# A change to a kernel

A Trainium2 kernel in raw Bass. Each change is traced through the code before it is run; then its result is given, and at the end why.

## The inputs

From the reference program:

~~~python
kernel_name = 'mk_lm_tower_d1_tok_ids256_r4_24edc1'
~~~

The reference program's inputs, by name, type and shape:

~~~text
x: int32 [64, 128]
fside_BS_t: float32 [64, 128]
L0_tok_weight: float32 [64, 256]
L0_attn_Wq: float32 [64, 512]
L0_attn_Wk: float32 [64, 512]
L0_attn_Wv: float32 [64, 512]
L0_attn_Wo: float32 [512, 64]
L0_ffn_router_w1: float32 [64, 32]
L0_ffn_router_b1: float32 [32]
L0_ffn_router_w2: float32 [32, 6]
L0_ffn_router_b2: float32 [6]
L0_ffn_expert_w1: float32 [6, 64, 64]
L0_ffn_expert_b1: float32 [6, 64]
L0_ffn_expert_w2: float32 [6, 64, 64]
L0_ffn_expert_b2: float32 [6, 64]
L0_ffn_expert_w3: float32 [6, 64, 64]
L0_ffn_expert_b3: float32 [6, 64]
~~~

## The kernel

This version passes the check below. Parts that the changes do not touch are left out, as marked.

~~~python
from contextlib import ExitStack
import concourse.bass as bass
from concourse import mybir
F32 = mybir.dt.float32
F32R = mybir.dt.float32r
BF16 = mybir.dt.bfloat16
I32 = mybir.dt.int32
ALU = mybir.AluOpType
ACT = mybir.ActivationFunctionType
AX = mybir.AxisListType
P = 128
D = 64
HEADS = 8
NV = 256
VK = NV // P
NB = 64
S = 128
E = 6
PAIRS = E // 2
EPS = 1e-5
SCALE = float(D) ** 0.5
CG = 8
NG = NV // CG
FB = 16
NF = D // FB
UG = 8
UNITS = NF * NG // UG
UPF = NG // UG
GS_RING, G2_RING, BD_RING = 3, 4, 3
UH = UG // 2
NC = 16
BH = NB // 2
BEHIND = 5
FIRST = 16
PARTS = ((0, 0, NB), (1, 0, NB), (2, 0, FIRST), (2, FIRST, NB))
HEAD_ORDER = (0, 2, 4, 6, 1, 3, 5, 7)
T_BANKS = (2, 3, 4, 0)
BANK_ORDER = (0, 2, 1, 3)
QT = 4
TB = 8
STEPS = NB // TB
TOK = TB * S
HT = TOK // 2
RT = 15
LAG = 1
Z = 3
GROWS = 2 * Z * Z * E
RING = 4
H_RING = 6
C_ID, C_IOTA, C_MASK, C_SEL, C_BM, C_TIE, C_CA, C_CB, C_END = (
    0, 128, 130, 138, 156, 161, 197, 197 + NC, 197 + 2 * NC)
A_BITS, B_BITS = 0x33, 0xCC
def home(r, m):
    return 4 * (m // 2) + 2 * r + m % 2
def build(nc, x_flat, x_t, consts, tab, wk, wqt, wvt, wo, rw1, rb1, rw2, rb2,
          w1, b1, w2, b2, w3, b3, out):
    vo_dram = nc.dram_tensor("vo_scratch", (NV, HEADS, D), F32, kind="Internal").ap()
    parts_dram = nc.dram_tensor("parts_scratch", (RING, Z * E, TOK), BF16, kind="Internal").ap()
    gate_dram = nc.dram_tensor("gate_scratch", (RING, E, TOK), F32, kind="Internal").ap()
    ids_dram = nc.dram_tensor("ids_scratch", (1, NB * S), BF16, kind="Internal").ap()
    with ExitStack() as ctx:
        def sem(name):
            return ctx.enter_context(nc.semaphore(name))
        def sb(name, shape, dt=F32, where=ctx):
            return where.enter_context(nc.sbuf_tensor(name, shape, dt))
        PS = ctx.enter_context(nc.psum_tensor("PS", [P, 8, 512], F32))
        cst = sb("cst", [P, C_END])
        ident = cst[:, C_ID:C_ID + P]
# ... lines 69 to 79 left out
        W3s = sb("W3s", [P, PAIRS, D])
        BB = sb("BB", [GROWS, 2, D], BF16)
# ... lines 82 to 84 left out
        A = sb("A", [P, NG // 2, NV], F32, att)
        VOr = sb("VOr", [P, NG // 2, D], F32, att)
        BD = [sb(f"BD{i}", [P, UH, QT, FB], F32, att) for i in range(BD_RING)]
# ... lines 88 to 109 left out
        WVO = sb("WVO", [P, HEADS, D], F32, setup)
        VOs = sb("VOs", [P, VK, HEADS * D], F32, setup)
        kT = sb("kT", [P, 4, NV], F32, setup)
        TS = sb("TS", [P, NG, CG, HEADS], F32, setup)
# ... lines 114 to 118 left out
        OH = [sb(f"OH{i}", [P, VK, TOK], BF16) for i in range(2)]
        rem_s = [sb(f"rem_s{i}", [P, VK, TB, FB]) for i in range(2)]
        H2 = [sb(f"H2{i}", [P, TB, D]) for i in range(H_RING)]
        xc = sb("xc", [P, TB, D])
        sq = sb("sq", [P, TB, D + 1])
        nrm = sb("nrm", [P, TB // 2, 2, D])
        st = sb("st", [P, 4, TB])
        X2 = [sb(f"X2{i}", [P, HT]) for i in range(RING)]
        RH = sb("RH", [P, TOK // 4])
        lg = sb("lg", [P, TB, E])
        lead, beats = sb("lead", [P, TB, E, E]), sb("beats", [P, TB, E, E])
        rank = sb("rank", [P, TB, E])
        ex, second, g1, both = (sb(n, [P, TB, E]) for n in ("ex", "second", "g1", "both"))
        gate = sb("gate", [P, D])
        rt = sb("rt", [P, 8, TB])
        GT = [sb(f"GT{i}", [TB * E, P]) for i in range(2)]
        WB = [sb(f"WB{i}", [P, PAIRS, TOK]) for i in range(RING)]
        GR = sb("GR", [TB * E, P])
        GZ = [sb(f"GZ{i}", [TB * E, Z, P], BF16) for i in range(2)]
        GP = [sb(f"GP{i}", [GROWS, HT], BF16) for i in range(RING)]
        H1 = [sb(f"H1{q}", [P, TOK]) for q in range(PAIRS)]
        H2g = [sb(f"H2g{q}", [P, TOK]) for q in range(PAIRS)]
        OT = sb("OT", [P, HT])
        Y = [sb(f"Y{i}", [P, TB, D]) for i in range(2)]
        ld_tab, ld_c, ld_x, ld_k, ld_q, ld_v, ld_o = (sem(n) for n in (
            "ld_tab", "ld_c", "ld_x", "ld_k", "ld_q", "ld_v", "ld_o"))
        ld_r, ld_w1, ld_b, ld_w2, ld_w3 = (sem(n) for n in ("ld_r", "ld_w1", "ld_b", "ld_w2", "ld_w3"))
        ln0, ln0_pool, const_ready, nT_ps, nT_sb, x_bits = (sem(n) for n in (
            "ln0", "ln0_pool", "const_ready", "nT_ps", "nT_sb", "x_bits"))
        ld_ids, ids_ok, ids_st = sem("ld_ids"), sem("ids_ok"), sem("ids_st")
        k_ps, k_act, k_dve, t_ps, t_act, t_dve = (sem(n) for n in ("k_ps", "k_act", "k_dve", "t_ps", "t_act", "t_dve"))
        wvo_ps, wvo_act, wvo_dve, vo_ps, vo_sb = (sem(n) for n in ("wvo_ps", "wvo_act", "wvo_dve", "vo_ps", "vo_sb"))
        vo_st, vo_ld = [sem(f"vo_st{k}") for k in range(VK)], [sem(f"vo_ld{k}") for k in range(VK)]
        oh_ready, cnt_ps, cnt_sb, cnt_ld = sem("oh_ready"), sem("cnt_ps"), sem("cnt_sb"), sem("cnt_ld")
        lg_ps, a_ready = sem("lg_ps"), sem("a_ready")
        bias_ps, sel_dve, bias_dve = sem("bias_ps"), sem("sel_dve"), sem("bias_dve")
        bd_ready, g_ps, gs_act, gs_dve = (sem(n) for n in ("bd_ready", "g_ps", "gs_act", "gs_dve"))
        sent = [[sem(f"sent{i}{j}") for j in range(4)] for i in range(GS_RING)]
        o_ps, o_sb, ot_ps, h_tab = (sem(n) for n in ("o_ps", "o_sb", "ot_ps", "h_tab"))
        x_ld = [sem(f"x_ld{i}") for i in range(2)]
        oh_b, h_ps, h_sb = sem("oh_b"), sem("h_ps"), sem("h_sb")
        rem_ok, mid_ok, lo_ok = (sem(n) for n in ("rem_ok", "mid_ok", "lo_ok"))
        cut_dve, cut_act, cut_pool = (sem(n) for n in ("cut_dve", "cut_act", "cut_pool"))
        ln_dve, ln_act, ln_pool = sem("ln_dve"), sem("ln_act"), sem("ln_pool")
        x_ps, x_sb, rh_ps, rh_sb = (sem(n) for n in ("x_ps", "x_sb", "rh_ps", "rh_sb"))
        nrm_half, turn_half = sem("nrm_half"), sem("turn_half")
        rl_ps, rt_dve, ex_act, gate_ready, gt_ps, gt_sb = (sem(n) for n in (
            "rl_ps", "rt_dve", "ex_act", "gate_ready", "gt_ps", "gt_sb"))
        gate_st = [sem(f"gate_st{i}") for i in range(2)]
        wb_ld = [[sem(f"wb_ld{i}{q}") for q in range(PAIRS)] for i in range(RING)]
        gp_ld = [sem(f"gp_ld{i}") for i in range(RING)]
        parts_ok, parts_st = sem("parts_ok"), [sem(f"parts_st{i}") for i in range(2)]
        lower_done = sem("lower_done")
        over_ps, over_sb = sem("over_ps"), sem("over_sb")
        l1_ps, h1_sb, l2_ps, h2_sb, l3_ps, ot_sb, y_ps, y_sb = (sem(n) for n in (
            "l1_ps", "h1_sb", "l2_ps", "h2_sb", "l3_ps", "ot_sb", "y_ps", "y_sb"))
        y_st = [sem(f"y_st{i}") for i in range(2)]
        B_G, B_LG, B_O, B_OT = 0, 4, 4, 6
        B_H, B_X, B_L1, B_L2, B_Y = 0, 1, 3, 5, 7
        C_RL = TOK // 4
        def x_load(eng, i):
            eng.dma_start(xb[i % 2][:], ids_dram[:, i * TOK:(i + 1) * TOK].broadcast_to([P, TOK]))\
               .then_inc(x_ld[i % 2], 16)
        def send_unit(eng, n):
            half = n // 2
            if half == 2 and n % 2 == 0:
                eng.wait_ge(lg_ps, UPF)
            if half == 3 and n % 2 == 0:
                eng.wait_ge(cnt_ps, 1)
            if half >= G2_RING and n % 2 == 0:
                if half % 2 == 0:
                    eng.wait_ge(lower_done, (half - G2_RING) // 2 + 1)
                else:
                    eng.wait_ge(o_ps, 4 * ((half - G2_RING) // 2 + 1))
            for m in BANK_ORDER:
                eng.wait_ge(gs_dve if m >= 2 else gs_act, 2 * n + m % 2 + 1)
                first = home(n % 2, m)
                eng.dma_start(G2[half % G2_RING][first::8, :, :],
                              Gs[n % GS_RING][:, m, :]).then_inc(sent[n % GS_RING][m], 16)
        def bank_sent(eng, n, m):
            eng.wait_ge(sent[n % GS_RING][m], 16 * (n // GS_RING + 1))
        def wb_count(s, q):
            return 32 * (s // RING + 1 - (s % RING == 0 and q == 0))
        def part_of(tab, i):
            return tab[:, :, i * TB:(i + 1) * TB, :].rearrange("p k b f -> p k (b f)")
        def upper(ap):
            return ap.bitcast(BF16).rearrange("p k b (f two) -> p k b f two", two=2)[:, :, :, :, 1]
        def last_of(ap, i):
            return ap[:, :, i * TB:(i + 1) * TB, (NF - 1) * FB:]
        def l2_bank(s, q):
            return B_L1 if (s, q) == (STEPS - 1, PAIRS - 1) else B_L2
        def two_banks(b):
            return PS[:, b:b + 2, :].rearrange("p b n -> p (b n)")
        def place(n):
            return (4 * ((n - BEHIND) // 4), (n - BEHIND) % 4) if n >= BEHIND else (0, -1)
        def part_of_table(ap, p, k):
            q, b0, b1 = PARTS[p]
            return ap[:, k, b0:b1, q * FB:(q + 1) * FB]
        def o_bank(m):
            return B_O + m % 2 if m < 4 * NF - 2 else B_G + m % 2
        def over(ap, n):
            return ap.unsqueeze(2).broadcast_to([ap.shape[0], ap.shape[1], n])
        def head_pair(ap, b):
            h = HEAD_ORDER[2 * b]
            return ap[:, :, :, h:h + 3:2].rearrange("p g c h -> p h g c")
        block = ctx.enter_context(nc.Block())
        @block.sync
        def _(sp):
            sp.dma_start(table[:], tab.rearrange("(k p) d -> p k d", p=P)).then_inc(ld_tab, 16)
            sp.dma_start(cst[:], consts).then_inc(ld_c, 16)
            sp.dma_start(wk_s[:], wk.rearrange("p (q m) -> p q m", m=P)).then_inc(ld_k, 16)
            sp.dma_start(wqt_s[:], wqt.rearrange("(q p) d -> p q d", p=P)).then_inc(ld_q, 16)
            sp.dma_start(R1[:], rw1).then_inc(ld_r, 16)
# ... lines 232 to 235 left out
            sp.dma_start(ids_dram.rearrange("o (b s) -> (o b) s", s=S), ids_b[:]).then_inc(ids_st, 16)
            sp.dma_start(W3s[:], w3.rearrange("(q p) o -> p q o", p=P)).then_inc(ld_w3, 16)
            for k in range(VK):
                sp.wait_ge(vo_sb, k + 1)
# ... lines 240 to 256 left out
            x_load(sp, 3)
            def result_out(s):
                sp.wait_ge(y_sb, s + 1)
                sp.dma_start(out[s * TB:(s + 1) * TB].rearrange("t p f -> p t f"), Y[s % 2][:]).then_inc(y_st[s % 2], 16)
            for i in range(STEPS + LAG):
                if i + 4 < STEPS:
                    sp.wait_ge(oh_b, VK * (i + 3))
                    x_load(sp, i + 4)
                if i >= 3:
                    result_out(i - 3)
                if i < STEPS:
                    sp.wait_ge(gt_sb, i + 1)
                    if i >= RING:
                        for q in range(PAIRS):
                            if wb_count(i - RING, q):
                                sp.wait_ge(wb_ld[i % RING][q], wb_count(i - RING, q))
                    sp.dma_start(gate_dram[i % RING].rearrange("e (t k) -> (e t) k", k=S),
                                 GT[i % 2][:]).then_inc(gate_st[i % 2], 16)
                    sp.wait_ge(parts_ok, 4 * (i + 1))
                    if i >= RING:
                        sp.wait_ge(gp_ld[i % RING], 32 * (i // RING))
                    sp.dma_start(parts_dram[i % RING].rearrange("(z e) (t k) -> (e t) z k", z=Z, k=S),
                                 GZ[i % 2][:]).then_inc(parts_st[i % 2], 16)
                    sp.wait_ge(gate_st[i % 2], 16 * (i // 2 + 1))
                    if i >= RING:
                        sp.wait_ge(h2_sb, PAIRS * (i - RING + 1))
                    for q in range(i == 0, PAIRS):
                        for e in range(2):
                            src = gate_dram[i % RING][2 * q + e:2 * q + e + 1].broadcast_to([D, TOK])
                            sp.dma_start(WB[i % RING][e * D:(e + 1) * D, q, :], src).then_inc(wb_ld[i % RING][q], 16)
                    sp.wait_ge(parts_st[i % 2], 16 * (i // 2 + 1))
                    if i >= RING:
                        sp.wait_ge(l3_ps, PAIRS * (i - RING + 1))
                    for u in range(2):
                        src = parts_dram[i % RING][:, u * HT:(u + 1) * HT]
                        sp.dma_start(GP[i % RING][u * Z * Z * E:(u + 1) * Z * Z * E, :],
                                     src.unsqueeze(0).broadcast_to([Z, Z * E, HT])).then_inc(gp_ld[i % RING], 16)
            for s in range(STEPS - 2, STEPS):
                result_out(s)
            for i in range(2):
                sp.wait_ge(y_st[i], 16 * (STEPS // 2))
        @block.gpsimd
        def _(pool):
            pool.memset(mhalf[:], -0.5).then_inc(const_ready, 1)
            pool.memset(sq0[:, :, D:], EPS).then_inc(const_ready, 1)
            pool.wait_ge(ln0, 4)
            pool.wait_ge(const_ready, 2)
            pool.tensor_tensor(lnt[:, 3, :], lnt[:, 1, :], mhalf[:, 0:VK], ALU.pow).then_inc(ln0_pool, 1)
            for u in range(2):
                pool.dma_start(W2s[u * D:(u + 1) * D].rearrange("h q e f -> h (q e) f"),
                               w2.rearrange("e h f -> h e f")).then_inc(ld_w2, 16)
            for n in range(UNITS):
                send_unit(pool, n)
            pool.wait_ge(o_ps, NF * 4)
            pool.wait_ge(h_tab, NF * 4 * VK)
            def cut(i):
                pool.tensor_tensor(rem_s[1][:], last_of(Htab[:], i), last_of(upper(Htab[:]), i), ALU.subtract)\
                    .then_inc(cut_pool, 1)
                pool.wait_ge(cut_pool, 3 * i - 2)
                pool.tensor_copy(last_of(Hmid[:], i), rem_s[1][:]).then_inc(cut_pool, 1)
                pool.wait_ge(cut_pool, 3 * i - 1)
                pool.tensor_tensor(last_of(Hlo[:], i), rem_s[1][:], last_of(Hmid[:], i), ALU.subtract)\
                    .then_inc(cut_pool, 1)
            def normalise(i):
                pool.wait_ge(ln_dve, 4 * i + 3)
                if i >= 3:
                    pool.wait_ge(parts_ok, 4 * (i - 1))
                else:
                    pool.wait_ge(cut_pool, (3, 9, 12)[i])
                pool.tensor_tensor(st[:, 3, :], st[:, 1, :], mhalf[:], ALU.pow).then_inc(ln_pool, 1)
            def gate_parts(i):
                n = 4 * i
                pool.wait_ge(gt_sb, i + 1)
                pool.wait_ge(ln_pool, min(i + 2, STEPS))
                pool.wait_ge(cut_pool, 3 * min(i + 3, STEPS - 1))
# ... lines 332 to 364 left out
        def _(act):
# ... lines 366 to 377 left out
            act.wait_ge(nT_ps, 1)
            act.activation(nT[:], PS[:, 6, 0:NV], ACT.Copy).then_inc(nT_sb, 1)
            for k in range(VK):
                act.wait_ge(vo_ps, k + 1)
                act.activation(VOs[:, k, :], PS[:, 6 + k, :], ACT.Copy).then_inc(vo_sb, 1)
            act.wait_ge(k_ps, 2)
            act.activation(kT[:, 1::2, :], PS[:, 1, :].rearrange("p (q c) -> p q c", c=NV), ACT.Copy).then_inc(k_act, 1)
            for b, n in ((0, 1), (1, 3)):
                act.wait_ge(t_ps, n)
# ... lines 387 to 389 left out
            def scores(r):
                act.wait_ge(lg_ps, r + 1)
                act.activation(A[:, r * UH:(r + 1) * UH, :].rearrange("p g a -> p (g a)"),
                               two_banks(B_LG + 2 * (r % 2)), ACT.Sigmoid, scale=SCALE).then_inc(a_ready, 1)
            def o_evac(m):
                act.wait_ge(o_ps, m + 1)
                if m >= 2:
                    act.wait_ge(ot_ps, m - 1)
                act.activation(O1[m % 2][:], PS[:, o_bank(m), :], ACT.Relu).then_inc(o_sb, 1)
            def middle(p, k):
                b0, b1 = PARTS[p][1:]
                act.wait_ge(rem_ok, VK * p + k + 1)
                act.activation(part_of_table(Hmid[:], p, k), rem[:, k, b0:b1], ACT.Copy).then_inc(mid_ok, 1)
            scores(0)
            scores(1)
            for n in range(UNITS):
                for j in (0, 1):
                    if n >= GS_RING:
                        bank_sent(act, n - GS_RING, j)
                    act.wait_ge(g_ps, QT * n + BANK_ORDER.index(j) + 1)
                    act.activation(Gs[n % GS_RING][:, j, :], PS[:, B_G + j, :], ACT.Copy).then_inc(gs_act, 1)
                if n + 2 < UPF:
                    scores(n + 2)
# ... lines 413 to 429 left out
            for k in range(VK):
                act.wait_ge(cut_dve, k + 1)
                act.activation(last_of(Hmid[:], 0)[:, k], rem_s[0][:, k], ACT.Copy).then_inc(cut_act, 1)
            def relu1(s, q):
                act.wait_ge(l1_ps, PAIRS * s + q + 1)
                if s >= 1:
                    act.wait_ge(l2_ps, PAIRS * (s - 1) + q + 1)
                for u in range(2):
                    ins = act.activation(H1[q][:, u * HT:(u + 1) * HT], PS[:, B_L1 + u, :], ACT.Relu,
                                         bias=b1_s[:, u, q:q + 1])
                ins.then_inc(h1_sb, 1)
            def take_h(i):
                act.wait_ge(h_ps, i + 1)
                if i >= H_RING:
                    act.wait_ge(y_sb, i - H_RING + 1)
                act.activation(H2[i % H_RING][:].rearrange("p t f -> p (t f)"), PS[:, B_H, :], ACT.Copy)\
                   .then_inc(h_sb, 1)
            def squares(i):
                act.wait_ge(ln_dve, 4 * i + 2)
                act.activation(sq[:, :, 0:D], xc[:], ACT.Square, scale=1.0 / SCALE).then_inc(ln_act, 1)
            def rows_out(i):
                act.wait_ge(x_ps, i + 1)
                if i >= RING:
                    act.wait_ge(l1_ps, PAIRS * (i - RING + 1))
                act.activation(X2[i % RING][:], PS[:, B_X + 1, :], ACT.Copy).then_inc(x_sb, 1)
            def hidden_out(i):
                act.wait_ge(rh_ps, i + 1)
                if i >= 1:
                    act.wait_ge(rl_ps, i)
                act.activation(RH[:].rearrange("p (u k) -> p u k", u=2), PS[:, B_X:B_X + 2, 0:S], ACT.Relu, bias=rb1_s[:, 0:1]).then_inc(rh_sb, 1)
            def gates_out(i):
                act.wait_ge(gt_ps, i + 1)
                if i >= 2:
                    act.wait_ge(gate_st[i % 2], 16 * (i // 2))
                    act.wait_ge(parts_ok, 4 * (i - 2) + 2)
                act.activation(GT[i % 2][:], PS[0:TB * E, B_H, 0:P], ACT.Copy).then_inc(gt_sb, 1)
            def first_pair_out(u):
                act.wait_ge(l2_ps, 1)
                act.activation(WB[0][:, 0, u * HT:(u + 1) * HT], PS[:, B_L2 + u, :], ACT.Copy).then_inc(over_sb, 1)
            act.wait_ge(ld_b, 48)
            act.wait_ge(ld_r, 64)
# ... lines 471 to 475 left out
            act.wait_ge(turn_half, 1)
            act.activation(X2[0][:, 0:HT // 2], PS[:, B_X + 1, 0:HT // 2], ACT.Copy)
            act.wait_ge(x_ps, 1)
            act.activation(X2[0][:, HT // 2:], PS[:, B_X, HT // 2:], ACT.Copy).then_inc(x_sb, 1)
            hidden_out(0)
            squares(1)
            relu1(0, 0)
            def weights(i, x):
                act.wait_ge(rt_dve, RT * i + (4, 11)[x])
                if x == 0:
                    act.activation(ex[:], ex[:], ACT.Exp).then_inc(ex_act, 1)
                else:
                    act.activation(rt[:, 5, :], rt[:, 4, :], ACT.Exp).then_inc(ex_act, 1)
            def layers_out(s):
                act.wait_ge(l3_ps, PAIRS * (s + 1))
                act.activation(OT[:], PS[:, B_Y, :], ACT.Copy).then_inc(ot_sb, 1)
            weights(0, 0)
            take_h(2)
# ... lines 494 to 509 left out
            squares(3)
            for i in range(2, STEPS + LAG):
                s = i - LAG
                if i < STEPS:
                    weights(i, 0)
                if i + 2 < STEPS:
                    take_h(i + 2)
                if 2 < i < STEPS - 1:
                    rows_out(i + 1)
                if i < STEPS:
                    weights(i, 1)
                relu1(s, 1)
                layers_out(s - 1)
                if i < STEPS:
                    gates_out(i)
                relu1(s, 2)
                if i == 2:
                    rows_out(3)
                if i + 2 < STEPS:
                    squares(i + 2)
                if i + 1 < STEPS:
                    hidden_out(i + 1)
                if s + 1 < STEPS:
                    relu1(s + 1, 0)
            layers_out(STEPS - 1)
        @block.tensor
        def _(pe):
            def warm(out, n):
                bits = mhalf[:].bitcast(BF16)[:, 1:2]
                for _ in range(n):
                    pe.matmul(out, bits.broadcast_to([P, P]), bits.broadcast_to([P, out.shape[-1]]), start=True, stop=True)
            pe.wait_ge(const_ready, 1)
            warm(PS[:, 0, :], 8)
            pe.wait_ge(ld_v, 16)
            pe.wait_ge(ld_o, 16)
            for h in range(HEADS):
                rows = slice(D * (h % 2), D * (h % 2) + D)
                for u in range(2):
                    ins = pe.matmul(PS[u * D:(u + 1) * D, 5 + 2 * (h % 2), h // 2 * D:(h // 2 + 1) * D],
                                    wvt_s[rows, h // 2, :], wo_s[rows, h // 2, :], start=True, stop=True,
                                    skip_group_check=True)
            ins.then_inc(wvo_ps, 1)
            pe.wait_ge(ld_c, 16)
            pe.wait_ge(ln0, 6)
            for k in range(VK):
                ins = pe.transpose(PS[:, 6, k * P:(k + 1) * P], nn0[:, k].rearrange("p u d -> p (u d)"), ident)
            ins.then_inc(nT_ps, 1)
            pe.wait_ge(nT_sb, 1)
            pe.wait_ge(wvo_act, 1)
            pe.wait_ge(wvo_dve, 1)
            for k in range(VK):
                rows = slice(D * k, D * k + D)
                pe.matmul(PS[:, 6 + k, :], nT[rows, k * P:(k + 1) * P], WVO[rows].rearrange("d h o -> d (h o)"),
                          start=True, stop=True).then_inc(vo_ps, 1)
            pe.wait_ge(ld_k, 16)
            for q in range(4):
                rows = slice(D * (q % 2), D * (q % 2) + D)
                ins = pe.matmul(PS[:, q % 2, (q // 2) * NV:(q // 2 + 1) * NV], wk_s[rows, q // 2, :], nT[rows, :],
                                start=True, stop=True)
                if q >= 2:
                    ins.then_inc(k_ps, 1)
# ... lines 571 to 574 left out
            for h in range(HEADS):
                rows = slice(D * (h % 2), D * (h % 2) + D)
                x = HEAD_ORDER.index(h)
                for u in range(2):
                    ins = pe.matmul(PS[u * D:(u + 1) * D, T_BANKS[x // 2], (x % 2) * NV:(x % 2 + 1) * NV],
                                    wqt_s[rows, h // 2, :], kT[rows, h // 2, :], start=True, stop=True,
                                    skip_group_check=True)
                if h % 4 >= 2:
                    ins.then_inc(t_ps, 1)
# ... lines 584 to 586 left out
            def logits(r):
# ... lines 588 to 593 left out
                for x in range(2):
                    for u in range(2):
                        for j in range(2):
                            rows = slice(D * j, D * j + D)
                            ins = pe.matmul(PS[u * D:(u + 1) * D, B_LG + 2 * (r % 2) + j, x * NV:(x + 1) * NV],
                                            TS[rows, r * UG + 2 * (2 * j + x) + u].rearrange("p c h -> p (c h)"),
                                            nT[rows, :], start=True, stop=True, skip_group_check=True)
                ins.then_inc(lg_ps, 1)
            def counts():
                pe.wait_ge(oh_ready, 2)
                pe.wait_ge(a_ready, 2)
                for b in range(BH):
                    for u in range(2):
                        ins = pe.matmul(PS[32 * u:32 * u + NC, 6, b * NC:(b + 1) * NC], OHa[:, u * BH + b, :],
                                        OHb[:, u * BH + b, :], start=True, stop=True)
                ins.then_inc(cnt_ps, 1)
            def bias():
                pe.wait_ge(sel_dve, 1)
                pe.wait_ge(ld_w3, 16)
                pe.wait_ge(a_ready, 4)
                for q in range(PAIRS):
                    ins = pe.matmul(PS[0:GROWS, 6, 0:D], selb2[:, q, :], W3s[:, q, :], start=(q == 0), stop=(q == 2))
                ins.then_inc(bias_ps, 1)
            def unit(n):
# ... lines 618 to 621 left out
                for w in range(2):
                    for x in range(UH):
                        for i in BANK_ORDER:
                            if n >= 1 and w == 0 and x == 0:
                                pe.wait_ge(gs_dve if i >= 2 else gs_act, 2 * (n - 1) + i % 2 + 1)
                            rows = slice(32 * i, 32 * i + 32)
                            ins = pe.matmul(PS[32 * x:32 * x + 32, B_G + i, w * NV:(w + 1) * NV],
# ... lines 629 to 656 left out
            def turn(m):
                pe.wait_ge(o_sb, m + 1)
                if m >= 2:
                    pe.wait_ge(h_tab, VK * (m - 1))
                for x in range(4):
                    ins = pe.transpose(PS[:, B_OT + m % 2, x * P:(x + 1) * P], O1[m % 2][:, x * P:(x + 1) * P], ident)
                ins.then_inc(ot_ps, 1)
# ... lines 664 to 708 left out
            def keep_warm(n):
                any_bits = cst[:].bitcast(BF16)
                for _ in range(n):
                    pe.matmul(PS[:, B_L1, 0:448], any_bits[:, 0:P], any_bits[:, 0:448], start=True, stop=True)
            def gather(i):
# ... lines 714 to 720 left out
                if i >= 3:
                    pe.wait_ge(gt_sb, i - 2)
                if i == 3:
                    pe.wait_ge(h2_sb, 1)
                high = upper(Htab[:])[:, :, i * TB:(i + 1) * TB].rearrange("p k b f -> p k (b f)")
                parts = (high, part_of(Hmid, i), part_of(Hlo, i))
# ... lines 727 to 749 left out
            def turn_rows(i):
                pe.wait_ge(ln_dve, 4 * i + 4)
                if i >= 1:
                    pe.wait_ge(rh_sb, i)
                    pe.wait_ge(rt_dve, RT * (i - 1) + 1)
                for j in range(TB // 2):
                    ins = pe.transpose(PS[:, B_X + 1, j * P:(j + 1) * P], nrm[:, j].rearrange("p u d -> p (u d)"), ident)
                ins.then_inc(x_ps, 1)
            def hidden(i):
                pe.wait_ge(x_sb, i + 1)
                if i == 0:
                    pe.wait_ge(ld_r, 64)
                if i >= 4:
                    pe.wait_ge(y_sb, i - 3)
                for j in range(4):
                    for u in range(2):
                        rows = slice(u * D, (u + 1) * D)
                        ins = pe.matmul(PS[32 * j:32 * j + 32, B_X + u, 0:S], R1[rows, :],
                                        X2[i % RING][rows, j * S:(j + 1) * S],
                                        start=True, stop=True, skip_group_check=True)
                ins.then_inc(rh_ps, 1)
            def router(i):
                pe.wait_ge(rh_sb, i + 1)
                for c in range(2):
                    ins = pe.matmul(PS[:, B_X + 1, C_RL + c * 4 * E:C_RL + (c + 1) * 4 * E], RH[:, c * P:(c + 1) * P], R2[:],
                                    start=True, stop=True)
                ins.then_inc(rl_ps, 1)
            def turn_gates(i):
                pe.wait_ge(gate_ready, i + 1)
                if i >= 1:
                    pe.wait_ge(gt_sb, i)
                pe.wait_ge(h_sb, min(i + 3, STEPS))
                pe.transpose(PS[0:D, B_H, 0:P], gate[:], ident).then_inc(gt_ps, 1)
            def gates_over(u):
                if u == 1:
                    pe.wait_ge(gt_sb, 1)
                for j in range(4):
                    for e in range(2):
                        ins = pe.matmul(PS[e * D:(e + 1) * D, (B_Y, B_H)[u], j * P:(j + 1) * P],
                                        gate[:, e * TB + 4 * u + j:e * TB + 4 * u + j + 1].broadcast_to([P, D]), ident,
                                        start=True, stop=True, skip_group_check=True)
                ins.then_inc(over_ps, 1)
            def layer1(s, q):
                if PAIRS * s + q >= 1:
                    pe.wait_ge(h1_sb, PAIRS * s + q)
                if s == 0 and q == 0:
                    pe.wait_ge(ld_w1, 16)
                for u, e in ((0, 0), (1, 1), (0, 1), (1, 0)):
                    rows = slice(u * D, (u + 1) * D)
                    ins = pe.matmul(PS[e * D:(e + 1) * D, B_L1 + u, :], W1s[rows, q * P + e * D:q * P + (e + 1) * D],
                                    X2[s % RING][rows, :], start=True, stop=True, skip_group_check=True)
                ins.then_inc(l1_ps, 1)
            def layer2(s, q):
                pe.wait_ge(h1_sb, PAIRS * s + q + 1)
                if s == 0 and q == 0:
                    pe.wait_ge(ld_w2, 32)
                if PAIRS * s + q == 1:
                    pe.wait_ge(over_sb, 2)
                elif PAIRS * s + q > 1 and l2_bank(s, q) == B_L2:
                    pe.wait_ge(h2_sb, PAIRS * s + q)
                for u, e in ((0, 0), (0, 1), (1, 1), (1, 0)):
                    rows = slice((u ^ e) * D, (u ^ e) * D + D)
                    ins = pe.matmul(PS[e * D:(e + 1) * D, l2_bank(s, q) + u, :], W2s[rows, q, e, :],
                                    H1[q][rows, u * HT:(u + 1) * HT], start=True, stop=True, skip_group_check=True)
                ins.then_inc(l2_ps, 1)
            def layer3(s, q):
                if q == 0 and s >= 1:
                    pe.wait_ge(ot_sb, s)
                if q == PAIRS - 1:
                    pe.wait_ge(gp_ld[s % RING], 32 * (s // RING + 1))
                    for u in range(2):
                        pe.matmul(PS[u * D:(u + 1) * D, B_Y, :], BB[:, u, :], GP[s % RING][:],
                                  start=False, stop=False, skip_group_check=True)
                pe.wait_ge(h2_sb, PAIRS * s + q + 1)
                for u in range(2):
                    ins = pe.matmul(PS[u * D:(u + 1) * D, B_Y, :], W3s[:, q, :], H2g[q][:, u * HT:(u + 1) * HT],
                                    start=(q == 0), stop=(q == PAIRS - 1), skip_group_check=True)
                ins.then_inc(l3_ps, 1)
            def turn_out(s):
                pe.wait_ge(ot_sb, s + 1)
                pe.wait_ge(rh_sb, min(s + 4, STEPS))
                if s >= 1:
                    pe.wait_ge(y_sb, s)
                for j in range(4):
                    ins = pe.transpose(PS[:, B_X, j * P:(j + 1) * P], OT[:, j * P:(j + 1) * P], ident)
                ins.then_inc(y_ps, 1)
            pe.wait_ge(gs_dve, 2 * UNITS)
            keep_warm(1)
            first_gather()
            keep_warm(3)
            gather(1)
            keep_warm(17)
            pe.wait_ge(nrm_half, 1)
            for j in range(TB // 2):
                if j == 2:
                    pe.wait_ge(ln_dve, 4)
                ins = pe.transpose(PS[:, B_X + 1 - j // 2, j * P:(j + 1) * P], nrm[:, j].rearrange("p u d -> p (u d)"), ident)
                if j == 1:
                    ins.then_inc(turn_half, 1)
            ins.then_inc(x_ps, 1)
# ... lines 850 to 865 left out
            layer1(1, 0)
            layer3(0, 0)
            turn_rows(2)
            turn_gates(1)
            hidden(2)
            layer2(0, 2)
            for i in range(2, STEPS + LAG):
                s = i - LAG
                if i >= 3:
                    turn_out(i - 3)
                if i < STEPS:
                    router(i)
                if i < STEPS - 2:
                    gather(i + 2)
                if 2 < i < STEPS - 1:
                    turn_rows(i + 1)
                layer1(s, 1)
                layer2(s, 0)
                layer3(s - 1, 1)
                layer3(s - 1, 2)
                if i < STEPS:
                    turn_gates(i)
                layer1(s, 2)
                layer2(s, 1)
                if i == 2:
                    turn_rows(3)
                    layer3(s, 0)
                if i + 1 < STEPS:
                    hidden(i + 1)
                if i != 2:
                    layer3(s, 0)
                if s + 1 < STEPS:
                    layer1(s + 1, 0)
                layer2(s, 2)
            layer3(STEPS - 1, 1)
            turn_out(STEPS - 2)
            layer3(STEPS - 1, 2)
            turn_out(STEPS - 1)
        @block.vector
        def _(dve):
            dve.wait_ge(ld_tab, 16)
            dve.tensor_reduce(lnt[:, 0, :], table[:], AX.X, ALU.add).then_inc(ln0, 1)
            dve.wait_ge(ln0, 1)
            dve.scalar_tensor_tensor(out=xc0[:], in0=lnt[:, 0, :].unsqueeze(2).broadcast_to([P, VK, D]),
                                     scalar=-1.0 / D, in1=table[:], op0=ALU.mult, op1=ALU.add).then_inc(ln0, 1)
            dve.wait_ge(ln0, 2)
            dve.scalar_tensor_tensor(out=sq0[:, :, 0:D], in0=xc0[:], scalar=1.0 / D, in1=xc0[:], op0=ALU.mult, op1=ALU.mult)\
               .then_inc(ln0, 1)
            dve.wait_ge(ln0, 3)
            dve.wait_ge(const_ready, 2)
            dve.tensor_reduce(lnt[:, 1, :], sq0[:], AX.X, ALU.add).then_inc(ln0, 1)
            dve.wait_ge(ln0_pool, 1)
            for u in range(2):
                dve.tensor_tensor(nn0[:, :, u, :], xc0[:], lnt[:, 3, :].unsqueeze(2).broadcast_to([P, VK, D]),
                                  ALU.mult).then_inc(ln0, 1)
            dve.wait_ge(ld_ids, 16)
            dve.tensor_copy(ids_b[:], ids_i[:]).then_inc(ids_ok, 1)
            dve.wait_ge(wvo_ps, 1)
            dve.tensor_copy(WVO[:, 1::2, :], PS[:, 7, 0:4 * D].rearrange("p (h o) -> p h o", o=D)).then_inc(wvo_dve, 1)
            def token_hots(n):
                oh, bits, at = ((OHa, xa, C_CA), (OHb, xc_, C_CB))[n]
                dve.wait_ge(x_bits, n + 1)
                dve.tensor_tensor(oh[:], bits[:].unsqueeze(2).broadcast_to([P, NB, NC]),
                                  cst[:, at:at + NC].unsqueeze(1).broadcast_to([P, NB, NC]), ALU.is_equal)\
                   .then_inc(oh_ready, 1)
# ... lines 931 to 942 left out
            def bias_rows():
                dve.wait_ge(ld_b, 48)
                for q in range(PAIRS):
                    ins = dve.tensor_scalar(selb2[:, q, :].rearrange("p (r e) -> p r e", e=E),
                                            cst[:, C_SEL + q * E:C_SEL + (q + 1) * E].unsqueeze(1)
                                            .broadcast_to([P, 2 * Z * Z, E]), b2_s[:, q:q + 1], None, ALU.mult)
                ins.then_inc(sel_dve, 1)
                dve.tensor_scalar(nb2_s[:], b2_s[:], -1.0, None, ALU.mult).then_inc(sel_dve, 1)
            def bd(n):
                fg, r = divmod(n, UPF)
                if fg == 0 and r % 2 == 0:
                    dve.wait_ge(vo_ld[r // 2], 32)
                if n >= BD_RING:
                    dve.wait_ge(g_ps, QT * (n - BD_RING + 1))
                vo = VOr[:, r * UH:(r + 1) * UH, fg * FB:(fg + 1) * FB]
                dve.tensor_tensor(BD[n % BD_RING][:], vo.unsqueeze(2).broadcast_to([P, UH, QT, FB]),
                                  cst[:, C_MASK:C_MASK + QT].unsqueeze(1).unsqueeze(3).broadcast_to([P, UH, QT, FB]),
                                  ALU.mult).then_inc(bd_ready, 1)
            def counts_out():
                dve.wait_ge(cnt_ps, 1)
                for u in range(2):
                    dve.tensor_copy(cnt_l[32 * u:32 * u + NC],
                                    PS[32 * u:32 * u + NC, 6, :].rearrange("a (b n) -> a n b", n=NC)).then_inc(cnt_sb, 1)
            def table_rows(m, b0=0, b1=NB):
                fg, j = divmod(m, 4)
                dve.wait_ge(ot_ps, m + 1)
                for k in range(VK):
                    o = Htab[:, k].rearrange("p b (f2 u f) -> p f2 u f b", u=2, f=FB // 2)[:, fg, :, 2 * j:2 * j + 2, :]
                    e = table[:, k].rearrange("p (f2 u f) -> p f2 u f", u=2, f=FB // 2)[:, fg, :, 2 * j:2 * j + 2]
                    src = PS[:, B_OT + m % 2, :].rearrange("p (f k u b) -> p k u f b", k=VK, u=2, b=NB)[:, k]
                    dve.tensor_tensor(o[:, :, :, b0:b1], src[:, :, :, b0:b1],
                                      e.unsqueeze(3).broadcast_to([P, 2, 2, b1 - b0]), ALU.add).then_inc(h_tab, 1)
            def mixture_weights(n):
                def column(c):
                    return cst[0:GROWS, C_BM + c:C_BM + c + 1]
                if n == 0:
                    dve.wait_ge(bias_ps, 1)
                    dve.tensor_tensor(b3f[:], PS[0:GROWS, 6, 0:D], b3_s[:], ALU.add).then_inc(bias_dve, 1)
                    dve.wait_ge(bias_dve, 1)
                    dve.tensor_copy(b3p[0][:], b3f[:]).then_inc(bias_dve, 1)
# ... lines 983 to 991 left out
                if n == 3:
                    for z in (1, 2):
                        dve.wait_ge(bias_dve, 5 + z)
                        dve.scalar_tensor_tensor(out=b3t[:], in0=b3p[z][:], scalar=column(z), in1=b3t[:],
                                                 op0=ALU.mult, op1=ALU.add).then_inc(bias_dve, 1)
                if n == 4:
                    dve.wait_ge(bias_dve, 8)
                    for u in range(2):
                        dve.tensor_scalar(BB[:, u, :], b3t[:], column(Z + u), None, ALU.mult).then_inc(bias_dve, 1)
            def remainder(p, k):
                q, b0, b1 = PARTS[p]
                dve.wait_ge(h_tab, VK * 4 * (q + 1))
                if q >= 1:
                    dve.wait_ge(lo_ok, VK * (q - 1) + k + 1)
                dve.tensor_tensor(rem[:, k, b0:b1], part_of_table(Htab[:], p, k), part_of_table(upper(Htab[:]), p, k),
                                  ALU.subtract).then_inc(rem_ok, 1)
            def low(p, k):
                b0, b1 = PARTS[p][1:]
                dve.wait_ge(mid_ok, VK * p + k + 1)
                dve.tensor_tensor(part_of_table(Hlo[:], p, k), rem[:, k, b0:b1], part_of_table(Hmid[:], p, k),
                                  ALU.subtract).then_inc(lo_ok, 1)
# ... lines 1013 to 1043 left out
            def one_hot_ids(i):
                dve.wait_ge(x_ld[i % 2], 16 * (i // 2 + 1))
                if i >= 2:
                    dve.wait_ge(h_ps, i - 1)
                for k in range(VK):
                    dve.tensor_scalar(OH[i % 2][:, k, :], xb[i % 2][:], cst[:, C_IOTA + k:C_IOTA + k + 1], None,
                                      ALU.is_equal).then_inc(oh_b, 1)
# ... lines 1051 to 1064 left out
            def cut():
                dve.wait_ge(h_tab, NF * 4 * VK)
                for k in range(VK):
                    dve.tensor_tensor(rem_s[0][:, k], last_of(Htab[:], 0)[:, k], last_of(upper(Htab[:]), 0)[:, k],
                                      ALU.subtract).then_inc(cut_dve, 1)
                for k in range(VK):
                    dve.wait_ge(cut_act, k + 1)
                    dve.tensor_tensor(last_of(Hlo[:], 0)[:, k], rem_s[0][:, k], last_of(Hmid[:], 0)[:, k], ALU.subtract)\
                       .then_inc(cut_dve, 1)
            def centre(i):
                dve.wait_ge(h_sb, i + 1)
                dve.tensor_reduce(st[:, 0, :], H2[i % H_RING][:], AX.X, ALU.add).then_inc(ln_dve, 1)
                dve.wait_ge(ln_dve, 4 * i + 1)
                dve.scalar_tensor_tensor(out=xc[:], in0=over(st[:, 0, :], D), scalar=-1.0 / D,
                                         in1=H2[i % H_RING][:], op0=ALU.mult, op1=ALU.add).then_inc(ln_dve, 1)
            def variance(i):
                dve.wait_ge(ln_act, i + 1)
                dve.tensor_reduce(st[:, 1, :], sq[:], AX.X, ALU.add).then_inc(ln_dve, 1)
            def normalise(i):
                dve.wait_ge(ln_pool, i + 1)
                if i >= 1:
                    dve.wait_ge(x_ps, i)
                dve.tensor_tensor(nrm[:].rearrange("p j u d -> p u j d"), xc[:].rearrange("p (u j) d -> p u j d", u=2),
                                  over(st[:, 3, :], D).rearrange("p (u j) d -> p u j d", u=2), ALU.mult)\
                   .then_inc(ln_dve, 1)
            def gate2(s, q):
                dve.wait_ge(l2_ps, PAIRS * s + q + 1)
                dve.wait_ge(wb_ld[s % RING][q], wb_count(s, q))
                if s >= 1:
                    dve.wait_ge(l3_ps, PAIRS * (s - 1) + q + 1)
                dve.scalar_tensor_tensor(out=H2g[q][:], in0=two_banks(l2_bank(s, q)), scalar=nb2_s[:, q:q + 1],
                                         in1=WB[s % RING][:, q, :], op0=ALU.max, op1=ALU.mult).then_inc(h2_sb, 1)
            def gate2_first():
                for u in range(2):
                    dve.wait_ge(over_ps, u + 1)
                    dve.wait_ge(over_sb, u + 1)
                    ins = dve.scalar_tensor_tensor(out=H2g[0][:, u * HT:(u + 1) * HT], in0=WB[0][:, 0, u * HT:(u + 1) * HT],
                                                   scalar=nb2_s[:, 0:1], in1=PS[:, (B_Y, B_H)[u], :],
                                                   op0=ALU.max, op1=ALU.mult)
                ins.then_inc(h2_sb, 1)
            def count_it(ins):
                ins.then_inc(rt_dve, 1)
            def then(ins, n):
                ins.then_inc(rt_dve, 1)
                dve.wait_ge(rt_dve, n)
# ... lines 1110 to 1122 left out
            def two_best(i):
                n = RT * i
                dve.wait_ge(rt_dve, n + 6)
                dve.wait_ge(ex_act, 2 * i + 1)
                count_it(dve.scalar_tensor_tensor(out=second[:], in0=rank[:], scalar=1.0, in1=ex[:],
                                                  op0=ALU.is_equal, op1=ALU.mult))
                then(dve.tensor_reduce(rt[:, 1, :], ex[:], AX.X, ALU.add), n + 8)
                count_it(dve.tensor_reduce(rt[:, 3, :], second[:], AX.X, ALU.add))
                then(dve.reciprocal(rt[:, 2, :], rt[:, 1, :]), n + 10)
                count_it(dve.scalar_tensor_tensor(out=rt[:, 4, :], in0=rt[:, 3, :], scalar=-1.0, in1=rt[:, 2, :],
                                                  op0=ALU.add, op1=ALU.mult))
            def gates(i):
# ... lines 1135 to 1144 left out
                dve.tensor_tensor(gate[:, 0:TB * E].rearrange("p (e t) -> p t e", t=TB), both[:], over(rt[:, 7, :], E),
                                  ALU.mult).then_inc(gate_ready, 1)
            def result(s):
                dve.wait_ge(y_ps, s + 1)
                if s >= 2:
                    dve.wait_ge(y_st[s % 2], 16 * (s // 2))
                dve.tensor_tensor(Y[s % 2][:].rearrange("p (u j) o -> p u j o", u=2),
                                  PS[:, B_X, :].rearrange("p (j u o) -> p u j o", u=2, o=D),
                                  H2[s % H_RING][:].rearrange("p (u j) o -> p u j o", u=2), ALU.add).then_inc(y_sb, 1)
            cut()
            dve.memset(gate[:, TB * E:D], 0.0)
# ... lines 1156 to 1188 left out
            gate2(0, 2)
            for i in range(2, STEPS + LAG):
                s = i - LAG
                if i < STEPS:
                    rank_experts(i)
                if i < STEPS:
                    two_best(i)
                if i == 2:
                    variance(3)
                if s >= 2:
                    result(s - 2)
                if i < STEPS:
                    gates(i)
                gate2(s, 0)
                if i == 2:
                    normalise(3)
                if i + 2 < STEPS:
                    centre(i + 2)
                gate2(s, 1)
                if i + 2 < STEPS:
                    variance(i + 2)
                if i + 3 < STEPS:
                    one_hot_ids(i + 3)
                gate2(s, 2)
                if i + 2 < STEPS:
                    normalise(i + 2)
            for s in range(STEPS - 2, STEPS):
                result(s)
_NAMES = ("x_flat", "x_t", "consts", "tab", "wk", "wqt", "wvt", "wo", "rw1", "rb1", "rw2", "rb2",
          "w1", "b1", "w2", "b2", "w3", "b3")
def shape_constants():
    import numpy as np
    c = np.zeros((P, C_END), np.float32)
    p = np.arange(P)
    c[:, C_ID:C_ID + P] = np.eye(P)
    for k in range(VK):
        c[:, C_IOTA + k] = p + k * P
    c[p, C_MASK + (p // HEADS) % QT] = 1
    for u in range(2):
        for z in range(Z):
            rows = slice((u * Z + z) * Z * E, (u * Z + z + 1) * Z * E)
            c[rows, C_BM + z] = 1
            c[rows, C_BM + Z + u] = 1
    for e in range(E):
        c[(e % 2) * D:(e % 2 + 1) * D, C_SEL + (e // 2) * E + e] = 1
        for f in range(E):
            c[:, C_TIE + e * E + f] = 0.0 if f < e else 1.2e-38 if f > e else 3e38
    for k in range(VK):
        for r in range(2):
            for m in range(QT):
                for i in range(4 * QT):
                    at, token = home(r, m) + 8 * i, k * P + (r * UG + 2 * (i // QT) + m // 2) * CG + m % 2 * QT + i % QT
                    c[:, C_CA + at // 8] = token & A_BITS
                    c[:, C_CB + at % 8 * VK + k] = token & B_BITS
    return c
def kernel(x, fside_BS_t, L0_tok_weight, L0_attn_Wq, L0_attn_Wk, L0_attn_Wv, L0_attn_Wo,
           L0_ffn_router_w1, L0_ffn_router_b1, L0_ffn_router_w2, L0_ffn_router_b2,
# ... lines 1246 to 1254 left out
    b3_rows = np.tile(np.asarray(L0_ffn_expert_b3), (2 * Z * Z, 1))
# ... lines 1256 to 1261 left out
    arrays = {
# ... lines 1263 to 1271 left out
        "rw1": np.tile(np.asarray(L0_ffn_router_w1), (2, 1)),
        "rb1": np.tile(np.asarray(L0_ffn_router_b1), 4).reshape(P, 1),
# ... lines 1274 to 1284 left out
    for name in _NAMES:
        arrays[name] = np.ascontiguousarray(arrays[name])
        args.append(nc.dram_tensor(name, arrays[name].shape, mybir.dt.from_np(arrays[name].dtype),
                                   kind="ExternalInput").ap())
    out = nc.dram_tensor("h_out", (NB, S, D), F32, kind="ExternalOutput").ap()
    build(nc, *args, out)
    result = run_bass_kernel_spmd(nc, [arrays], core_ids=[0])
    return result.results[0]["h_out"]
~~~

## The check

Each version is built for the chip and then run in the instruction-level simulator with its race detector on. The run must end, and the outputs must be finite and agree with the reference within bounds. A version can fail by a data race, a semaphore race, a deadlock, NaN or inf, wrong values, a read of memory that it has not written, or a refusal by the build. The simulator fills memory that was never written with NaN and refuses most reads of bytes that still belong to an earlier tile. The race detector takes semaphore waits and drains, with what follows from them, as order. Queue order serves between TensorE's matmuls and transposes, except in the row-tile case below; on another engine it does not order a compute instruction's write after an earlier compute instruction's read, whatever the distance. It also counts as data races, when nothing orders them, two engines on one PSUM bank and 32-partition quadrant, reads included; two matmuls from different row tiles of one tiling mode into one bank and quadrant; and two Pool instructions in which different Q7 cores both read or both write the same 16 partitions, the cores being counted from each operand's start partition. A wait on an engine's compute instruction covers its earlier compute instructions. Most reads of SBUF or PSUM bytes last written under another tensor's name are refused, padding included.

## Change 1, to the kernel above

~~~diff
--- before.py
+++ after.py
@@ -173,6 +173,7 @@
         l1_ps, h1_sb, l2_ps, h2_sb, l3_ps, ot_sb, y_ps, y_sb = (sem(n) for n in (
             "l1_ps", "h1_sb", "l2_ps", "h2_sb", "l3_ps", "ot_sb", "y_ps", "y_sb"))
         y_st = [sem(f"y_st{i}") for i in range(2)]
+        ot_half, y_half, y_last = sem("ot_half"), sem("y_half"), sem("y_last")
         B_G, B_LG, B_O, B_OT = 0, 4, 4, 6
         B_H, B_X, B_L1, B_L2, B_Y = 0, 1, 3, 5, 7
         C_RL = TOK // 4
@@ -207,6 +208,14 @@
             return ap[:, :, i * TB:(i + 1) * TB, (NF - 1) * FB:]
         def l2_bank(s, q):
             return B_L1 if (s, q) == (STEPS - 1, PAIRS - 1) else B_L2
+        def half_of_last(ap, x):
+            return ap.rearrange("p (u j) f -> p u j f", u=2)[:, :, 2 * x:2 * x + 2]
+        def half_out(u, x):
+            t0 = (STEPS - 1) * TB + u * (TB // 2) + 2 * x
+            return out[t0:t0 + 2].rearrange("t p f -> p t f")
+        def half_in(u, x):
+            j0 = u * (TB // 2) + 2 * x
+            return Y[(STEPS - 1) % 2][:, j0:j0 + 2]
         def two_banks(b):
             return PS[:, b:b + 2, :].rearrange("p b n -> p (b n)")
         def place(n):
@@ -291,10 +300,13 @@
                         src = parts_dram[i % RING][:, u * HT:(u + 1) * HT]
                         sp.dma_start(GP[i % RING][u * Z * Z * E:(u + 1) * Z * Z * E, :],
                                      src.unsqueeze(0).broadcast_to([Z, Z * E, HT])).then_inc(gp_ld[i % RING], 16)
-            for s in range(STEPS - 2, STEPS):
-                result_out(s)
-            for i in range(2):
-                sp.wait_ge(y_st[i], 16 * (STEPS // 2))
+            result_out(STEPS - 2)
+            for x in range(2):
+                sp.wait_ge(y_half, x + 1)
+                sp.dma_start(half_out(0, x), half_in(0, x)).then_inc(y_last, 16)
+            sp.wait_ge(y_st[0], 16 * (STEPS // 2))
+            sp.wait_ge(y_st[1], 16 * (STEPS // 2 - 1))
+            sp.wait_ge(y_last, 64)
         @block.gpsimd
         def _(pool):
             pool.memset(mhalf[:], -0.5).then_inc(const_ready, 1)
@@ -531,7 +543,11 @@
                     hidden_out(i + 1)
                 if s + 1 < STEPS:
                     relu1(s + 1, 0)
-            layers_out(STEPS - 1)
+            act.wait_ge(l3_ps, PAIRS * STEPS)
+            act.activation(OT[:, 0:HT // 2], PS[:, B_Y, 0:HT // 2], ACT.Copy).then_inc(ot_sb, 1)
+            for x in range(2):
+                act.wait_ge(y_half, x + 1)
+                act.dma_start(half_out(1, x), half_in(1, x)).then_inc(y_last, 16)
         @block.tensor
         def _(pe):
             def warm(out, n):
@@ -900,7 +916,14 @@
             layer3(STEPS - 1, 1)
             turn_out(STEPS - 2)
             layer3(STEPS - 1, 2)
-            turn_out(STEPS - 1)
+            pe.wait_ge(ot_sb, STEPS)
+            pe.wait_ge(y_sb, STEPS - 1)
+            for j in range(4):
+                if j == 2:
+                    pe.wait_ge(ot_half, 1)
+                ins = pe.transpose(PS[:, B_X + j // 2, (j % 2) * P:(j % 2 + 1) * P], OT[:, j * P:(j + 1) * P], ident)
+                if j % 2 == 1:
+                    ins.then_inc(y_ps, 1)
         @block.vector
         def _(dve):
             dve.wait_ge(ld_tab, 16)
@@ -1212,8 +1235,15 @@
                 gate2(s, 2)
                 if i + 2 < STEPS:
                     normalise(i + 2)
-            for s in range(STEPS - 2, STEPS):
-                result(s)
+            result(STEPS - 2)
+            dve.wait_ge(l3_ps, PAIRS * STEPS)
+            dve.tensor_copy(OT[:, HT // 2:], PS[:, B_Y, HT // 2:]).then_inc(ot_half, 1)
+            dve.wait_ge(y_st[(STEPS - 1) % 2], 16 * (STEPS // 2 - 1))
+            for x in range(2):
+                dve.wait_ge(y_ps, STEPS + x)
+                dve.tensor_tensor(half_of_last(Y[(STEPS - 1) % 2], x),
+                                  PS[:, B_X + x, 0:2 * P].rearrange("p (j u o) -> p u j o", u=2, o=D),
+                                  half_of_last(H2[(STEPS - 1) % H_RING], x), ALU.add).then_inc(y_half, 1)
 _NAMES = ("x_flat", "x_t", "consts", "tab", "wk", "wqt", "wvt", "wo", "rw1", "rb1", "rw2", "rb2",
           "w1", "b1", "w2", "b2", "w3", "b3")
 def shape_constants():
~~~

### Trace

1. Hunks in diff order.
- New semaphores `ot_half`, `y_half`, `y_last`.
- Helpers `half_of_last`, `half_out`, `half_in`: views of `Y`, `H2` and `out` for step STEPS-1.
- Sync tail: `result_out(STEPS - 2)` stays. The last result leaves as two u=0 DMAs behind `y_half`, and the final waits change to `y_st[0]`, `y_st[1]`, `y_last`.
- Scalar tail: `layers_out(STEPS - 1)` becomes a copy of `PS[:, B_Y, 0:HT // 2]` into the first half of `OT`, then two u=1 DMAs.
- Tensor tail: `turn_out(STEPS - 1)` is replaced by four transposes into banks `B_X + j // 2`, with `y_ps` counted twice.
- Vector tail: `result(STEPS - 1)` is replaced by a copy of `PS[:, B_Y, HT // 2:]` into the second half of `OT`, then two adds into `Y` counted on `y_half`.

2. Numbers. NB = 64 and TB = 8, so STEPS = 8; TOK = 1024, HT = 512, PAIRS = 3, LAG = 1. The banks are B_X = 1, B_X + 1 = 2 and B_Y = 7. The last step is 7, so it uses `Y[1]` and `H2[7 % 6]` = `H2[1]`.

3. Do the helper shapes and addresses match? `half_of_last` on [128, 8, 64] gives [128, 2, 2, 64]. The PSUM operand `PS[:, B_X + x, 0:2 * P]`, with (j u o) and j = 2, u = 2, o = 64, gives the same shape. Transpose j turns `OT` columns 128j to 128j+127 into token rows with columns (u, o), which is tile t = 4u + j. For x = 1 the transposes are j = 2 and 3, at bank columns 0 and 128 of bank 2, so the j offset 2x agrees. `half_out(1, 1)` starts at 56 + 4 + 2 = 62 and `half_in(1, 1)` at 6. Each add fills both u halves of its j pair before `y_half` reaches x + 1, so each DMA reads written bytes. The values agree.

4. Semaphore totals. `y_st[0]` counts s = 0, 2, 4, 6, which is 64 = 16 * 4. `y_st[1]` counts s = 1, 3, 5, which is 48 = 16 * 3, matching both new waits. The loop on sync runs `result_out(i - 3)` up to i = 8, so s = 5 is issued there and s = 6 after it. `y_last` receives four DMAs of 16, and its only wait is for the total 64, so increments from two queues cannot satisfy it early. `ot_sb` ends at 8; `y_ps` is 7 after `turn_out(6)`, then 8 and 9, matching `STEPS + x`. `y_sb` ends at 7 and PE waits for STEPS - 1 = 7.

5. Can the tail deadlock? PE: `layer3(7, 2)` gives `l3_ps` = 24, which releases ACT (`ot_sb` = 8) and DVE (`ot_half` = 1). DVE reaches its copy after `result(6)`, which needs `y_ps` 7 from `turn_out(6)`, issued before `layer3(7, 2)`. PE then has `ot_sb` 8 and `y_sb` 7, transposes j = 0, 1, then j = 2, 3 after `ot_half`. DVE waits `y_st[1]` at 48, which sync's output of step 5 supplies without needing the tail. The adds run, then the DMAs. No cycle appears.

6. Waits removed with `turn_out(7)`: `ot_sb` 8 and `y_sb` 7 return; `rh_sb` at min(11, 8) = 8 does not. Bank 2 is now written too. Is ACT's `hidden_out(7)` read of banks 1 and 2 still ordered? `turn_out(6)` on PE already waited for `rh_sb` min(10, 8) = 8. Router logits of step 7 in bank 2 are consumed in `rank_experts` or later, whose lines are left out; the DVE calls for i = 7 precede `result(6)`, and `y_sb` 7 covers DVE's earlier instructions. Those banks are free.

7. `OT` reuse. The previous readers are the transposes of `turn_out(6)`, which precede `layer3(7, 2)` on PE; `l3_ps` 24 therefore covers them for both ACT and DVE. ACT's full write of `OT` for step 6 was awaited by PE through `ot_sb` 7 in that same `turn_out(6)`, so DVE's write to the second half follows it. The two new writes touch disjoint columns.

8. `Y[1]` was last read by the output of step 5, covered by the wait at 48. `H2[1]` for step 7 was filled by `take_h(7)`, which DVE awaited in `centre(7)`. PE writes bank 2 while DVE may add from bank 1: those are different banks, and `y_ps` 9 orders the second add.

9. Bank 7 at the tail. ACT: `act.wait_ge(l3_ps, PAIRS * STEPS)`, then a read of `PS[:, B_Y, 0:HT // 2]`, columns 0 to 255. DVE: `dve.wait_ge(l3_ps, PAIRS * STEPS)`, then a read of `PS[:, B_Y, HT // 2:]`, columns 256 to 511. Both cover all 128 partitions, hence all four quadrants, of one 2 KiB bank. Does anything order the pair?
- ACT before DVE: DVE would need a wait reaching `ot_sb` = 8. Its waits before the copy are those of `result(6)` (`y_ps` 7, `y_st[0]`), which PE produced having seen only `ot_sb` 7, and `l3_ps` 24, which `layer3(7, 2)` produces without waiting for `ot_sb` 8.
- DVE before ACT: `ot_half` is awaited only by PE before j = 2, and ACT's copy has no wait on it. ACT's `y_half` waits come after its copy.
So neither direction is ordered, and the same increment releases both.

10. Does disjoint columns or read-only access excuse it? The Trainium skill's page on PSUM states that ScalarE reading against VectorE reading on one bank and quadrant raises `PSUM_COLLISION`, disjoint columns included, and that the guard must be by bank and quadrant. The check also counts reads of two engines on one bank and quadrant. The 512-column output sits entirely in bank 7, so splitting columns does not change the bank.

11. Operand legality: DVE and ACT may read PSUM, the copies are fp32, and a DMA issued on the ACT queue is legal. Each add has one PSUM input. No build refusal shows.

12. Weighing. Counts, addresses, values and reuse close; the unordered ACT and DVE reads of bank 7 in step 9 do not, and no wait on any schedule separates them. The forecast is a data race in the form of a PSUM bank conflict at the tail.

Verdict before the run: it fails with a data race (chance of passing: 4 in 100).

### Result

The version failed with a data race.

~~~text
PsumBankConflict: PSUM bank conflict (core 0): Activation READ(PS) and the earlier DVE READ(PS) both use PSUM bank 7, partitions 0-31, and nothing orders them: the earlier instruction is DVE instruction #345 and engine Activation is only synchronized with DVE instructions through #343.
Prior Instruction I-3810 : DVE TensorCopy wait:S[l3_ps]>=24 out=[dt.float32@OT_set+256:[[512, 128], [1, 256]]] in=[dt.float32@PS_set+3840:[[4096, 128], [1, 256]]]  update:S[ot_half]++1
Current Instruction I-995 : ACT Activation wait:S[l3_ps]>=24 out=[dt.float32@OT_set:[[512, 128], [1, 256]]] in=[dt.float32@PS_set+3584:[[4096, 128], [1, 256]], 0, 1, 0] func=ActivationFunctionType.Copy  update:S[ot_sb]++1
~~~

## Trying a fix

Step 9 found this: the message's DVE read at `PS_set+3840` and Activation read at `PS_set+3584` are its two bank 7 copies, both released by `l3_ps` 24. One direction must be ordered; a DVE wait for `ot_sb` 8 keeps both copies and lets the first transposes start.

~~~diff
--- before.py
+++ after.py
@@ -1238,4 +1238,5 @@
             result(STEPS - 2)
             dve.wait_ge(l3_ps, PAIRS * STEPS)
+            dve.wait_ge(ot_sb, STEPS)
             dve.tensor_copy(OT[:, HT // 2:], PS[:, B_Y, HT // 2:]).then_inc(ot_half, 1)
             dve.wait_ge(y_st[(STEPS - 1) % 2], 16 * (STEPS // 2 - 1))
~~~

ACT's half copy raises `ot_sb` to 8 on completion, so the DVE read of bank 7 now follows it. ACT's copy waits only for `l3_ps` 24, and its `y_half` waits come later, so no cycle forms. PE still waits for `ot_half` before j = 2. The remaining risk is a second conflict hidden by the first, perhaps in bank 2 or in left-out router lines; the printed waits appear to cover those. Chance of passing: 93 in 100.

The patched version passed the check.

The run confirms that no fault remains in the simulator once DVE waits for `ot_sb` at 8; the patched version was not run on a chip. The patch cures the fault by ordering the two reads of bank 7. It gives up their overlap, but keeps the split copies, the early transposes and the halved output. An ACT wait on `ot_half` before its copy would order them too, but would hold back the first transposes.

## Why change 1 failed

The deciding rule is the check's: reads by two engines on one PSUM bank and 32-partition quadrant need an order between them. The Trainium skill's page on PSUM agrees, and adds that colliding readers mostly got wrong data, so values copied on a chip could be wrong. Before the change, `layers_out(STEPS - 1)` alone read the bank at the tail, in one ACT instruction, so no second reader existed.

The trace in hindsight. The forecast was right. Step 9 decided it, and step 10 closed the excuse of disjoint columns. One clause of step 9 is loose: it credits PE with `y_st[0]`, which the output DMAs on sync raise. The count that `result(6)` needs comes from the output of step 4, so it carries no `ot_sb` 8 either. Step 6 rested partly on the left-out `rank_experts`, but closed it with the printed wait on `y_sb` at 7. The failing run stops at the conflict and so does not test the later adds and DMAs. The patched version keeps the helpers, the `y_half` and `y_last` counts and both output queues unchanged, which supports steps 3, 4, 5 and 8 in the simulator.

To carry over. When a PSUM evacuation is split by columns between ScalarE and VectorE, check whether both halves lie in one bank and quadrant. If so, a shared wait on the producer does not keep the two reads apart.
